# A change to a kernel

A Trainium2 kernel in raw Bass. Each change is traced through the code before it is run; then its result is given, and at the end why.

## The inputs

From the reference program:

~~~python
kernel_name = 'mk_macaron_d1_jaxref_r4_f77b80'
~~~

The reference program's inputs, by name, type and shape:

~~~text
L0_attn_x: float32 [2, 4096, 256]
L0_attn_Wq: float32 [256, 256]
L0_attn_bq: float32 [256]
L0_attn_Wk: float32 [256, 256]
L0_attn_bk: float32 [256]
L0_attn_Wv: float32 [256, 256]
L0_attn_bv: float32 [256]
L0_attn_Wo: float32 [256, 256]
L0_attn_bo: float32 [256]
L0_ffn_mix_kernel: float32 [3, 256]
L0_ffn_W1: float32 [9, 256, 64]
L0_ffn_b1: float32 [9, 64]
L0_ffn_W2: float32 [9, 64, 256]
L0_ffn_b2: float32 [9, 256]
L0_ffn_Wo1: float32 [256, 64]
L0_ffn_bo1: float32 [64]
L0_ffn_Wo2: float32 [64, 9]
L0_ffn_bo2: float32 [9]
L0_ffn_gamma: float32 [256]
L0_ffn_beta: float32 [256]
~~~

## The kernel

This version passes the check below. Parts that the changes do not touch are left out, as marked.

~~~python
import concourse.bass as bass
from concourse import mybir
from contextlib import ExitStack
F32 = mybir.dt.float32
F16 = mybir.dt.float16
BF16 = mybir.dt.bfloat16
ALU = mybir.AluOpType
ACT = mybir.ActivationFunctionType
AX = mybir.AxisListType
P = 128
B, S, D = 2, 4096, 256
NP, DM = 9, 64
DC = D // P
TT = 512
SUB = TT // P
NTT = B * S // TT
NT = S // TT
# ... lines 18 to 27 left out
EARLY = 5
# ... lines 29 to 36 left out
def macaron(nc, x, Wq, bq, Wk, bk, Wv, bv, Wo, bo, mix, W1, b1, W2, b2, Wo1, bo1, Wo2, bo2,
# ... lines 38 to 45 left out
    with ctx:
# ... lines 47 to 50 left out
        def cols(a, at, n):
            return a[:, bass.ds(at, n)]
        R1 = sb("R1", [P, RING * SUB * TT])
# ... lines 54 to 77 left out
        X = R1[:, X_AT:]
# ... lines 79 to 92 left out
        KV_hi = a2.take(S // P * D, F16)
        KV_lo = a2.take(S // P * D, F16)
# ... lines 95 to 102 left out
        rows_in = [cols(X, i * SUB * D, SUB * D) for i in range(EARLY)]
        rows_in += [a3.take(SUB * D)] * (NT - EARLY)
        xr_beside = rows_in[NT - 1]
# ... lines 106 to 182 left out
        scaled_done, xb_done, x1_done, stored = sem("scaled_done"), sem("xb_done"), sem("x1_done"), sem("stored")
# ... lines 184 to 186 left out
        a_hi, a_lo, aT_psum, aT_hi, aT_lo = sem("a_hi"), sem("a_lo"), sem("aT_psum"), sem("aT_hi"), sem("aT_lo")
        q_psum, q_hi_done, spare_free = sem("q_psum"), sem("q_hi_done"), [sem("spare_free0"), sem("spare_free1")]
        s_psum, abs_done, tri_done, max_done = sem("s_psum"), sem("abs_done"), sem("tri_done"), sem("max_done")
# ... lines 190 to 211 left out
        def blocks(eng, b, j, m):
            return within(eng, b * BLOCKS + 2 * (j * (j + 1)) + SUB * m, B * BLOCKS)
# ... lines 214 to 217 left out
        def spare(j):
            return 2 * NT - 1 if is_int(j, NT - 1) else 2 + 2 * j
# ... lines 220 to 222 left out
        KEYS = 3
        def has_keys(j):
            return not isinstance(j, int) or EARLY <= j + KEYS < NT
# ... lines 226 to 235 left out
        def is_int(j, value):
            return isinstance(j, int) and j == value
# ... lines 238 to 241 left out
        def last_step(j):
            return is_int(j, NT - 1)
# ... lines 244 to 257 left out
        def over_pairs(eng, j, pair):
# ... lines 259 to 261 left out
            if is_int(j, NT - 1):
                for m in range(1, j - 1):
                    pair(m)
            elif not is_int(j, 2):
# ... lines 266 to 318 left out
        def _(sp):
# ... lines 320 to 353 left out
            def ffn(ph, src, dst):
# ... lines 355 to 372 left out
                def store(t):
                    g = use(ph, t)
                    sp.wait_ge(x1_done, 16 * (g + 1))
# ... lines 376 to 387 left out
                for t in turns():
# ... lines 389 to 398 left out
                    elif on(t - 1):
# ... lines 400 to 404 left out
                        elif ph == 0 and t - 1 + NT - NTT < EARLY:
                            load_first(x1_t, 0, [t - 1 + NT - NTT])
            def load_first(src, i, tiles):
                for t in tiles:
                    sp.dma_start(rows4(rows_in[t]), dram_tile(src, i + t)).then_inc(f_in[t], 16)
            def attention(b):
                def load_keys(t):
                    sp.dma_start(rows4(rows_in[t]), dram_tile(x1_t, b * NT + t)).then_inc(a_in, 16)
                def load_residual(j, rows=xr):
                    s = b * NT + j
                    if rows is xr:
                        sp.wait_ge(x2_stored, 16 * (s - 1 if is_int(j, NT - 1) else s) + 1)
# ... lines 417 to 427 left out
                for t in range(EARLY + 1, NT):
                    sp.wait_ge(aT_lo, DC * (b * NT + t) + DC)
                    sp.wait_ge(a_lo, b * NT + t)
# ... lines 431 to 437 left out
                sp.wait_ge(a_lo, b * NT + NT)
# ... lines 439 to 441 left out
                sp.wait_ge(pv_done, blocks(sp, b, NT - 1, 0) + SUB)
# ... lines 443 to 446 left out
                sp.wait_ge(pv_done, blocks(sp, b, NT - 1, 1) + SUB)
                load_first(*first, range(EARLY - 1, EARLY))
                store(NT - 2, xr_beside)
                if b == B - 1:
                    sp.wait_ge(pv_done, blocks(sp, b, NT - 1, 2) + SUB)
# ... lines 452 to 464 left out
        def _(pool):
# ... lines 466 to 491 left out
            def ffn(ph):
# ... lines 493 to 499 left out
                    g.tensor_tensor(y_rstd[:, :], y_var[:, :], half[:, :], ALU.pow).then_inc(r_rstd, 1)
                def residual(t):
                    k = use(ph, t)
                    if ph == 0 and t == 0:
                        pool.wait_ge(w2_ready, 1)
                    pool.wait_ge(n_done, k + 1)
                    if k >= 1:
                        pool.wait_ge(xb_done, 16 * k)
                    g.dma_start(rows4(x_rows(t)), beta_b[:, :].unsqueeze(1).to_broadcast([P, SUB, D]),
                                accum_op=ALU.add).then_inc(xb_done, 16)
                def mixed_low(t):
                    at = use(ph, t) % XBUF * DC * TT
                    pool.wait_ge(xhi_done, use(ph, t) + 1)
                    g.tensor_tensor(cols(xlo, at, DC * TT), xm, cols(xhi, at, DC * TT), ALU.subtract)\
                        .then_inc(xlo_done, 1)
                def residual_added(t):
                    k = use(ph, t)
                    pool.wait_ge(scaled_done, k + 1)
                    pool.wait_ge(xb_done, 16 * (k + 1))
                    if k >= 1:
                        pool.wait_ge(x1_done, 16 * k)
                    g.dma_start(n_rows(t), x_rows(t), accum_op=ALU.add).then_inc(x1_done, 16)
                def row_scale(u):
                    pool.wait_ge(last_sq, u + 1)
                    g.tensor_scalar(last_var_s[:, u:u + 1], y_sq[:, u:u + 1], 1.0 / D, EPS, ALU.mult, ALU.add)\
                        .then_inc(last_eps, 1)
                    pool.wait_ge(last_eps, u + 1)
                    g.tensor_tensor(last_rstd_s[:, u:u + 1], last_var_s[:, u:u + 1], half[:, u:u + 1], ALU.pow)\
                        .then_inc(last_rstd, 1)
                def turn(t):
                    if on(t - 1) and not by_rows(ph, t - 1):
                        result_scale(t - 1)
                    if t >= 0 and mix_on(ph, t + MIX):
                        mixed_low(t + MIX)
                    if on(t) and t < NTT - 1:
                        residual(t)
                    if t == NTT - 2:
                        residual(NTT - 1)
                    if by_rows(ph, t):
                        row_scale(0)
                        row_scale(1)
                    if on(t - 1) and not by_rows(ph, t - 1) and not left_over(ph, t - 1):
                        residual_added(t - 1)
                    if by_rows(ph, t):
                        row_scale(2)
                        row_scale(3)
                    if on(t + STATS) and not early(ph, t + STATS):
                        k = use(ph, t + STATS)
                        if k >= 2:
                            pool.wait_ge(n_done, k - 1)
                        norm_scale(counted(ph, t + STATS) + 1, rows_set(ph, t + STATS),
                                   (n_var, n_eps, n_rstd, n_neg, n_shift))
                    elif first_of(ph, t):
                        first_scales(0, first_of(ph, t))
                    if on(t - 1) and left_over(ph, t - 1):
                        residual_added(t - 1)
                for t in turns():
                    turn(t)
            def attention(b):
                def key_scale(t, i):
                    if t > EARLY:
                        pool.wait_ge(a_done, b * (NT - EARLY) + t - EARLY)
                    value = b * (NT - EARLY) + t - EARLY + 1
                    norm_scale(value, i, (a_var, a_eps, a_rstd, a_neg, a_part), scale=XS)
                    wait_apart(pool, a_part, value)
                    g.tensor_scalar(shift[:, i, :], shift[:, i, :], XS * BETA, None, ALU.add).then_inc(a_shift, 1)
                def key_low(t):
# ... lines 567 to 575 stand in the diff
                    key_low(t)
                pool.wait_ge(a_done, (b + 1) * (NT - EARLY))
                first_scales(b + 1, range(EARLY))
            def first_scales(n, tiles):
                for t in tiles:
                    value, i = n * EARLY + t + 1, FIRST_SET + t
                    norm_scale(value, i, (f_var, f_eps, f_rstd, f_neg, f_shift))
                    g.tensor_scalar(key_rstd[:, t, :], rstd[:, i, :], XS, None, ALU.mult)
                    wait_apart(pool, f_shift, value)
                    g.tensor_scalar(key_shift[:, t, :], shift[:, i, :], XS, XS * BETA, ALU.mult, ALU.add)\
                        .then_inc(f_scaled, 1)
            ffn(0)
            for b in range(B):
                attention(b)
            ffn(1)
        @block.vector
        def _(dve):
            v = nc.vector
            v.memset(w2_s[:, 0:D], 0.0).then_inc(w2_cleared, 1)
            def prepare_first():
                w1h, w1l = (w[:, :, :].rearrange("p a b -> p (a b)") for w in (w1_hi, w1_lo))
                dve.wait_ge(weights_in, 16 * W1_LOADS)
                v.tensor_scalar(kmix[:, :, :], kmix[:, :, :], XS, None, ALU.mult).then_inc(kmix_ready, 1)
                v.tensor_scalar(w1h, w1_s, WS, None, ALU.mult).then_inc(w1_step, 1)
                v.tensor_scalar(b1c[:, 1:HC], b1_s[:, 1:HC], XS * WS, None, ALU.mult)
                v.tensor_scalar(b1c[DM:P, 0:1], b1_s[DM:P, 0:1], XS * WS, None, ALU.mult)
                dve.wait_ge(pool_const, POOL_CONSTS)
                v.tensor_copy(ident16[:, :], ident[:, :])
                dve.wait_ge(w1_step, 1)
                v.scalar_tensor_tensor(out=w1l, in0=w1_s, scalar=WS, in1=w1h, op0=ALU.mult, op1=ALU.subtract)\
                    .then_inc(w1_ready, 1)
                dve.wait_ge(kmix_ready, 1)
            w2h, w2l = (w[:, :, :].rearrange("p a b -> p (a b)") for w in (w2_hi, w2_lo))
            def w2_means():
                dve.wait_ge(w2_in, 16 * W2_LOADS)
                v.tensor_reduce(w2_mean[:, :], w2_s.rearrange("p (c d) -> p c d", c=HC), AX.X, ALU.add)\
                    .then_inc(w2_step, 1)
                v.tensor_scalar(gamma_b[:, :], gamma_b[:, :], 0.5, None, ALU.mult)
                v.tensor_scalar(beta_b[:, :], beta_b[:, :], 0.5, None, ALU.mult)
                dve.wait_ge(w2_step, 1)
                v.tensor_scalar(w2_mean[:, :], w2_mean[:, :], -1.0 / D, None, ALU.mult).then_inc(w2_step, 1)
            def w2_centred():
                dve.wait_ge(w2_step, 2)
                for c in range(HC):
                    ins = v.tensor_scalar(cols(w2_s, c * D, D), cols(w2_s, c * D, D), w2_mean[:, c:c + 1], None, ALU.add)
                ins.then_inc(w2_step, 1)
                dve.wait_ge(w2_step, 3)
                v.tensor_scalar(w2_last[:, :], cols(w2_s, LAST * D, D), WS, None, ALU.mult)
                v.tensor_scalar(w2h, w2_s, WS, None, ALU.mult).then_inc(w2_step, 1)
            def w2_lows():
                dve.wait_ge(w2_step, 4)
                v.scalar_tensor_tensor(out=w2l, in0=w2_s, scalar=WS, in1=w2h, op0=ALU.mult, op1=ALU.subtract)\
                    .then_inc(w2_ready, 1)
            def fold_offsets():
                dve.wait_ge(attention_weights_in, 16 * ATTENTION_LOADS)
                v.tensor_scalar(bqkv_s[:, 0:3 * DC], bqkv_s[:, 0:3 * DC], 1.0 / (D * BETA), None, ALU.mult)\
                    .then_inc(fold_step, 1)
                v.memset(wvo_hi[:, :, D:D + 8], WS / (D * BETA))
                v.memset(wvo_lo[:, :, D:D + 8], 0.0)
                dve.wait_ge(fold_step, 1)
                dve.wait_ge(fold_sums_done, 1)
                v.scalar_tensor_tensor(out=off_s[:, 0:3 * DC], in0=off_s[:, 0:3 * DC], scalar=-1.0 / D,
                                       in1=bqkv_s[:, 0:3 * DC], op0=ALU.mult, op1=ALU.add).then_inc(fold_step, 1)
            def fold_products():
                dve.wait_ge(wqk_hi_done, 1)
                v.scalar_tensor_tensor(out=wqk_lo[:, :, :].rearrange("p c d -> p (c d)"), in0=PS[:, 7, :], scalar=WS,
                                       in1=wqk_hi[:, :, :].rearrange("p c d -> p (c d)"), op0=ALU.mult,
                                       op1=ALU.subtract)
# ... lines 644 to 652 left out
                ins = v.scalar_tensor_tensor(out=wvo_lo[:, :, 0:D], in0=wvo_f, scalar=WS, in1=wvo_hi[:, :, 0:D],
                                             op0=ALU.mult, op1=ALU.subtract)
# ... lines 655 to 698 left out
            def mixed_low(ph, t):
                at = use(ph, t) % XBUF * DC * TT
                dve.wait_ge(xhi_done, use(ph, t) + 1)
                v.tensor_tensor(cols(xlo, at, DC * TT), xm, cols(xhi, at, DC * TT), ALU.subtract)\
# ... lines 703 to 716 left out
            def tile_weighted_low(s):
                dve.wait_ge(u_hi_done, s + 1)
                v.scalar_tensor_tensor(out=U_lo, in0=ps_u.rearrange("p c s -> p (c s)"), scalar=US, in1=U_hi,
                                       op0=ALU.mult, op1=ALU.subtract).then_inc(u_done, 1)
            def output(s, u, rows=xr):
                banks = last_banks if is_int(s, NTT - 1) else ps_x
# ... lines 723 to 733 left out
            def ffn(ph):
# ... lines 735 to 789 left out
                def added_sums(t):
                    dve.wait_ge(x1_done, 16 * (t + 1))
# ... lines 792 to 831 left out
                def masked_low(t, i):
                    c, n = GROUPS[i]
                    dve.wait_ge(hhi_done, groups_before(ph, t) + i + 1)
                    if c == 0:
                        v.tensor_tensor(chunk(hlo, t, 0)[0:DM, :], masked_chunk(t, 0)[DM:P, :], chunk(hhi, t, 0)[DM:P, :],
                                        ALU.subtract)
                        c, n = 1, n - 1
                    v.tensor_tensor(chunk(hlo, t, c, n), masked_chunk(t, c, n), chunk(hhi, t, c, n), ALU.subtract)\
# ... lines 840 to 917 left out
                    w2_centred()
                    mixed_low(ph, 1)
                    w2_lows()
                    sums(4)
                    before(2)
                    choose(1)
                    behind(2)
                    masked(0, 0)
                    masked(0, 1)
                    mixed_low(ph, 2)
                    masked(0, 2)
                    masked(0, 3)
                    masked_low(0, 0)
                    masked(0, 4)
                    masked_low(0, 1)
                    sums(5)
                else:
                    before(1)
                    choose(0)
                    for u in range(SUB):
                        output(NTT - 1, u)
                    behind(1)
                    for u in range(SUB):
                        output_sums(NTT - 1, u, xr)
                    mixed_low(ph, 1)
                    before(2)
                    masked(0, 0)
                    masked(0, 1)
                    behind(2)
                    choose(1)
                    masked(0, 2)
                    masked(0, 3)
                    mixed_low(ph, 2)
                    masked_low(0, 0)
                    masked(0, 4)
                    masked_low(0, 1)
                    masked_low(0, 2)
                    input_moments(5)
                for t in range(NTT + 1) if ph == 0 else range(NTT - 1):
                    turn(t)
                if ph == 1:
                    last_turns(NTT - 1)
            def attention(b):
                s_last = b * NT - 1
                def key_stats(t, i):
                    n = b * (NT - EARLY) + t - EARLY
                    dve.wait_ge(a_in, 16 * n + 16)
                    if not isinstance(t, int) or t > EARLY:
                        dve.wait_ge(a_shift, n)
                    row_sums(rows_in[NT - 1], 0, i, a_stat)
                    row_moments(i, a_stat, a_var, n + 1)
                def key_row(t, u, b=b):
                    rows = rows_in[t]
                    if u == 0:
                        dve.wait_ge(f_scaled, b * EARLY + t + 1)
                        dve.wait_ge(f_in[t], 16 * (b + 1))
                    ins = v.tensor_scalar(cols(rows, u * D, D), cols(rows, u * D, D), key_rstd[:, t, u:u + 1],
                                          key_shift[:, t, u:u + 1], ALU.mult, ALU.add)
                    if u == SUB - 1:
                        ins.then_inc(a_rows[t], 1)
                def key_rows(t):
                    for u in range(SUB):
                        key_row(t, u)
                def keyT_low(t, c, bank, b=b):
                    dve.wait_ge(aT_hi, DC * (b * NT + t) + c + 1)
                    v.tensor_tensor(cols(KT_lo, c * S + t * TT, TT), PS[:, bank + c, :],
                                    cols(KT_hi, c * S + t * TT, TT), ALU.subtract).then_inc(aT_lo, 1)
# ... lines 985 to 990 stand in the diff
                    v.scalar_tensor_tensor(out=cols(q_lo, at, TT), in0=ps_x[:, c, :], scalar=QS / (XS * WS),
                                           in1=cols(q_hi, at, TT), op0=ALU.mult, op1=ALU.subtract)\
                        .then_inc(spare_free[c], 1)
                def score_max(j, m, i, diagonal, before, ring_m):
                    n = before + i
                    lo = i * P if diagonal else 0
                    at = ring_m + i * TT + lo
                    dve.wait_ge(abs_done, n + SUB + 1)
                    if diagonal:
                        v.tensor_tensor(cols(ring, at, P), cols(ring, at, P), tri[:, :], ALU.add)\
                            .then_inc(tri_done, 1)
                        dve.wait_ge(tri_done, SUB * (b * NT + j) + i + 1)
                    if isinstance(m, int) and m == 0 and i == 0:
                        v.tensor_copy(run_max[:, :], cols(ring, at, TT)).then_inc(max_done, 1)
                    else:
                        dve.wait_ge(max_done, n)
                        v.tensor_tensor(run_max[:, lo:], run_max[:, lo:], cols(ring, at, TT - lo), ALU.max)\
                            .then_inc(max_done, 1)
                def shifted(i, diagonal, ring_n):
                    lo = i * P if diagonal else 0
                    at = ring_n + i * TT + lo
                    v.tensor_tensor(cols(ring, at, TT - lo), cols(ring, at, TT - lo), max_row[:, lo:], ALU.subtract)\
                        .then_inc(sub_done, 1)
                def p_low(i, diagonal, before):
                    lo = i * P if diagonal else 0
                    dve.wait_ge(phi_done, before + i + 1)
                    v.tensor_tensor(p_lo[:, i * TT + lo:(i + 1) * TT], pf[:, (i % 2) * TT + lo:(i % 2 + 1) * TT],
                                    p_hi[:, i * TT + lo:(i + 1) * TT], ALU.subtract).then_inc(plo_done, 1)
                def weighted_low(j):
                    tile_weighted_low(b * NT + j)
                def ahead_key_low(t, c):
                    keyT_low(t, c, ahead_key_bank(t), b + 1)
                def next_keys(m, i):
                    if m == 3 and i < SUB:
                        key_row(2, i, b + 1)
                    if m == 4 and 2 <= i < SUB:
                        ahead_key_low(0, i - 2)
                    if m == 5 and 2 <= i < SUB:
                        ahead_key_low(1, i - 2)
                    if m == 6 and i < DC:
                        q_low(0, i, b + 1)
                    if m == 6 and 2 <= i < SUB:
                        ahead_key_low(2, i - 2)
                    if m == NT - 1 and 3 <= i <= SUB:
                        q_low(1, i - 3, b + 1)
                def next_tiles(m, i):
                    if m == 5 and i == 0:
                        set_beginnings()
                        dve.wait_ge(edges_set, 3)
                    if m == 6 and 1 <= i <= 2:
                        mixed_before(1, 0, i - 1)
                    if m == 6 and i == 3:
                        mixed_behind(1, 0, 0)
                    if m == NT - 1 and i == 0:
                        mixed_behind(1, 0, 1)
                    if m == NT - 1 and i == SUB:
                        mixed_low(1, 0)
                following = next_keys if b + 1 < B else next_tiles
                def superblock(j, m, diagonal):
                    before, ring_m = blocks(dve, b, j, m), ring_at(dve, j, m)
                    return [(j, m, i, diagonal, before, ring_m) for i in range(SUB)]
                def one_by_one(j, m, diagonal):
                    return [[x] for x in superblock(j, m, diagonal)]
                def group(maxima, value, beside):
                    if value:
                        v_before, v_ring = blocks(dve, b, *value[:2]), ring_at(dve, *value[:2])
                    for i in range(SUB):
                        if value:
                            if i == 0 and is_int(value[1], 0):
# ... lines 1060 to 1063 left out
                            elif not is_int(value[1], 0):
# ... lines 1065 to 1071 left out
                def step(j):
                    s = b * NT + j
                    late = not isinstance(j, int) or j >= 2
                    if has_keys(j):
                        key_stats(j + KEYS, FIRST_SET)
                    dve.wait_ge(maxT_psum, s + 1)
                    v.tensor_reduce(max_col[:, :], rows4(ps_x[:, 0, :]), AX.X, ALU.max).then_inc(spare_free[0], 1)
                    def first(i):
                        if has_o(j) and i == 1:
                            weighted_low(j - 1)
                        if is_int(j, 0) and i == SUB:
                            for c in range(DC):
                                q_low(j + 2, c)
                    def last_pair(i):
                        if last_step(j):
                            following(NT - 2, i)
                        if has_next(j, 2):
                            if is_int(j, 1) and i in (2, 3):
                                q_low(j + 2, i - 2)
                            if not is_int(j, 1) and i < DC:
                                q_low(j + 2, i)
                        if has_keys(j) and i == 3:
                            keyT_low(j + KEYS, 0, SPARE_BANK)
                    def diagonal(i):
                        if last_step(j):
                            following(NT - 1, i)
                        if has_keys(j) and i == 0:
                            keyT_low(j + KEYS, 1, SPARE_BANK)
                        if has_o(j) and not is_int(j, NT - 1) and i >= 1:
                            output(s - 1, i - 1)
                    def first_pair(i):
                        if i == 0:
                            for u in range(SUB):
                                output_sums(s - 2, u, xr)
                        if is_int(j, NT - 2):
                            first_moments(b + 1, i)
                        if is_int(j, NT - 1):
                            for u in ((), (0, 1), (2,), (3,), ())[i]:
                                output(s - 1, u, xr_beside)
                            if i == SUB:
                                for u in range(SUB):
                                    output_sums(s - 1, u, xr_beside)
                    more, nxt = has_next(j, 1), j + 1
                    def pair(m):
                        if not more:
                            maxima = []
                        elif is_int(m, 0):
                            x = superblock(nxt, 1, False)
                            maxima = [begun[2:3], [begun[3], x[0]], x[1:3], x[3:]]
                        else:
                            maxima = one_by_one(nxt, m + 1, False)
                        group(maxima, (j, m, False), first_pair if is_int(m, 0) else
                              (lambda i: following(m, i)) if last_step(j) else lambda i: None)
                    if more:
                        begun = superblock(nxt, 0, False)
                        group([[x] for x in begun[:2]] + [[], []] if late else [[x] for x in begun], None, first)
                    else:
                        weighted_low(j - 1)
                    over_pairs(dve, j, pair)
                    if has_o(j):
                        group(one_by_one(nxt, j, False) if more else [], (j, j - 1, False), last_pair)
                    group(one_by_one(nxt, nxt, True) if more else [], (j, j, True), diagonal)
                if b == 0:
                    key_lows(0)
                    key_lows(1)
                    result_scaled(0, NTT - 2)
                    for c in range(DC):
                        q_low(0, c)
                    key_lows(2)
                    key_rows(3)
                    for c in range(DC):
                        q_low(1, c)
                    key_rows(4)
# ... lines 1145 to 1150 stand in the diff
                    weighted_low(-1)
                    for i in range(2):
                        score_max(*maxima[i])
                    output(s_last, 0)
                    output(s_last, 1)
                    score_max(*maxima[2])
                    score_max(*maxima[3])
# ... lines 1158 to 1163 stand in the diff
                        keyT_low(AHEAD_KEYS + 1, c, LATE_BANK)
                    for u in range(SUB):
                        output_sums(s_last, u, xr)
                over_steps(dve, step)
            ffn(0)
            for b in range(B):
                attention(b)
            ffn(1)
        @block.scalar
        def _(act):
            a = nc.scalar
            act.sem_inc(abs_done, SUB)
            nT_v = nT.rearrange("p (c s) -> p c s", c=DC)
            def normalised(ph, t):
                g, i = use(ph, t), rows_set(ph, t)
                if early(ph, t):
                    act.wait_ge(f_shift, B * EARLY + t + 1)
                    act.wait_ge(f_in[t], 16 * (B + 1))
                else:
                    act.wait_ge(n_shift, counted(ph, t) + 1)
                if ph == 1 and not early(ph, t):
                    act.wait_ge(x_in[t % NT], 16 * loads(ph, t))
                if t >= NT:
                    act.wait_ge(stored, 16 * (g - NT + 1))
                elif ph == 1 and t == EARLY:
                    act.wait_ge(x2_stored, 16 * NTT + 1)
                for u in range(SUB):
                    ins = a.activation(cols(n_rows(t), u * D, D), cols(x_rows(t), u * D, D), ACT.Identity,
                                       bias=shift[:, i, u:u + 1], scale=rstd[:, i, u:u + 1])
                ins.then_inc(n_done, 1)
            def transposed(ph, t):
                act.wait_ge(nT_psum, use(ph, t) + 1)
                a.activation(nT_v[:, :, bass.ds(t % NT * TT + 1, TT)], ps_n, ACT.Copy).then_inc(nT_done, 1)
            def middle(ph, t):
                g = use(ph, t)
                act.wait_ge(nT_done, g + 1)
                if g >= 1:
                    act.wait_ge(xlo_done, g)
                for c in range(DC):
                    a.activation(cols(xm, c * TT, TT), cols(nT, c * NTC + t % NT * TT + 1, TT), ACT.Copy,
                                 scale=kmix[:, c, 1:2]).then_inc(xa_done, 1)
            def x_high(ph, t):
                g = use(ph, t)
                act.wait_ge(mix_done, DC * g + DC)
                if g >= XBUF:
                    act.wait_ge(h_psum, (HC - 1) * (g - XBUF + 1))
                a.activation(cols(xhi, g % XBUF * DC * TT, DC * TT), xm, ACT.Copy).then_inc(xhi_done, 1)
            def squares(ph, t):
                g = use(ph, t)
                act.wait_ge(y_done, g + 1)
                if g >= 1:
                    act.wait_ge(r_eps, g)
                for u in range(SUB):
                    ins = a.activation(cols(square, u * D, D), cols(n_rows(t), u * D, D), ACT.Square, accum_out=y_sq[:, u:u + 1])
                ins.then_inc(sq_done, 1)
            def row_squares(t):
                act.wait_ge(r_eps, use(1, t))
                for u in range(SUB):
                    act.wait_ge(last_y, u + 1)
                    a.activation(cols(square, u * D, D), cols(n_rows(t), u * D, D), ACT.Square,
                                 accum_out=y_sq[:, u:u + 1]).then_inc(last_sq, 1)
            def first_key_rows(t):
                act.wait_ge(f_scaled, t + 1)
                act.wait_ge(f_in[t], 16)
                for u in range(SUB):
                    at = cols(rows_in[t], u * D, D)
                    ins = a.activation(at, at, ACT.Identity, bias=key_shift[:, t, u:u + 1], scale=key_rstd[:, t, u:u + 1])
                ins.then_inc(a_rows[t], 1)
            def ffn(ph):
# ... lines 1233 to 1291 left out
                def turn(t):
# ... lines 1293 to 1302 left out
                    elif last and not (ph == 0 and t == NTT):
# ... lines 1304 to 1362 left out
            def attention(b):
                def key_row(t, u, b=b):
                    rows = rows_in[t]
# ... lines 1366 to 1372 left out
                def key_rows(t):
                    rows = rows_in[t if isinstance(t, int) else NT - 1]
# ... lines 1375 to 1385 left out
                def key_high(t):
                    rows_wait(act, b, t)
                    a.activation(cols(KV_hi, t * SUB * D, SUB * D), rows_in[t if isinstance(t, int) else NT - 1],
                                 ACT.Copy).then_inc(a_hi, 1)
# ... lines 1390 to 1419 left out
                def weighted(j):
                    act.wait_ge(pv_done, blocks(act, b, j + 1, 0) + SUB)
# ... lines 1422 to 1424 left out
                def group(before, score, value, beside):
                    if before:
                        p_before, p_ring = blocks(act, b, *before[:2]), ring_at(act, *before[:2])
                    if score:
                        s_before, s_ring = blocks(act, b, *score[:2]), ring_at(act, *score[:2])
                    if value:
                        v_before, v_ring = blocks(act, b, *value[:2]), ring_at(act, *value[:2])
# ... lines 1432 to 1466 left out
                def step(j):
# ... lines 1468 to 1471 left out
                    def first(i):
                        if i == 1:
                            maxima()
                        if is_int(j, 0) and i >= 2:
                            q_high(j + 2, i - 2)
                    def first_pair(i):
# ... lines 1478 to 1480 left out
                        if has_keys(j) and i == 3:
                            key_rows(j + KEYS)
                    def last_pair(i):
                        if last_step(j):
                            following(NT - 2, i)
                        if more2:
                            if is_int(j, 1) and i in (2, 3):
                                q_high(j + 2, i - 2)
                        if has_keys(j) and i == 0:
                            key_high(j + KEYS)
                        if has_keys(j) and i >= 2:
                            keyT_high(j + KEYS, i - 2, SPARE_BANK)
                    if has_o(j):
                        weighted(j - 1)
                    if more:
                        group((j + 1, 0, False), (j + 1, 1, is_int(j, 0)), None, first)
                    else:
                        maxima()
                    over_pairs(act, j, lambda m: group((j + 1, m + 1, False) if more else None,
                                                       (j + 1, m + 2, False) if more else None,
                                                       (j, m, False), first_pair if is_int(m, 0) else
# ... lines 1502 to 1507 left out
                if b == 0:
# ... lines 1509 to 1519 left out
                    absolute(SUB - 1, True, blocks(act, b, 0, 0), ring_at(act, 0, 0))
# ... lines 1521 to 1525 left out
                else:
                    weighted(-1)
                    group(None, (0, 0, True), None, lambda i: None)
                    absolute(SUB - 1, True, blocks(act, b, 0, 0), ring_at(act, 0, 0))
# ... lines 1530 to 1546 left out
        def _(pe):
# ... lines 1548 to 1593 left out
            def hidden(ph, t, c):
# ... lines 1595 to 1600 left out
                elif before:
# ... lines 1602 to 1607 left out
            def output(s, k, u):
                banks = last_banks if is_int(s, NTT - 1) else ps_x
# ... lines 1610 to 1631 left out
            def ffn(ph):
# ... lines 1633 to 1649 left out
                def path(t, c):
# ... lines 1651 to 1654 left out
                    elif c == 0 and g >= 1:
# ... lines 1656 to 1665 left out
                    for u in range(SUB):
# ... lines 1667 to 1670 left out
                        elif c == 0:
# ... lines 1672 to 1764 left out
            def attention(b):
                def keys(t, c, bank, b=b):
                    rows_wait(pe, b, t)
                    transpose_rows(PS[:, bank + c, :], rows_in[t if isinstance(t, int) else NT - 1], c)\
# ... lines 1769 to 1785 left out
                def values(before, m, i, diagonal):
# ... lines 1787 to 1789 left out
                    for c in range(DC):
                        ins = split_product(ps_u[:, c, lo:],
                                            [((cols(KV_hi, at + c * P, P), cols(KV_lo, at + c * P, P)),
                                              (p_hi[:, i * TT + lo:(i + 1) * TT], p_lo[:, i * TT + lo:(i + 1) * TT]))],
                                            is_int(m, 0) and i == 0, i == SUB - 1, skip=True)
                    ins.then_inc(pv_done, 1)
                def group(score, value, beside):
                    if score:
                        s_before, q = blocks(pe, b, *score[:2]), (score[0] & 1) * (DC * TT)
                    if value:
                        v_before = blocks(pe, b, *value[:2])
                    if score and is_int(score[1], 0):
                        uses = 0 if is_int(score[0], 0) else 2 * score[0] - 1
# ... lines 1803 to 1817 left out
                        if i == 0:
                            keys_wait(0, b + 1)
                            pe.wait_ge(x2_done, SUB * (b * NT + NT - 1))
                        query(0, (b + 1) * SPARE, i)
                    if m == 5 and i >= 2:
                        keys(2, i - 2, ahead_key_bank(2), b + 1)
                    if m == 6 and i >= 2:
                        if i == 2:
                            keys_wait(1, b + 1)
                        query(1, (b + 1) * SPARE + 1, i - 2)
                def next_tiles(m, i):
                    if m == 4 and i == 0:
                        pe.wait_ge(x2_done, SUB * (b * NT + NT - 1))
                        transposed(1, 0)
                    if m == 5 and i == 2:
                        transposed(1, 1)
                following = next_keys if b + 1 < B else next_tiles
                def step(j):
                    s = b * NT + j
                    k = b * SPARE + spare(j)
                    if is_int(j, 0) and b >= 1:
                        pe.wait_ge(x2_done, SUB * s)
                    if has_o(j) and not is_int(j, 1):
                        pe.wait_ge(x2_done, SUB * s - SUB - 1)
                    pe.wait_ge(spare_free[0], k + 1)
                    pe.wait_ge(max_done, blocks(pe, b, j + 1, 0))
                    for u in range(SUB):
                        ins = t_.transpose(ps_x[:, 0, u * P:(u + 1) * P], run_max[:, u * P:(u + 1) * P], ident[:, :])
                    ins.then_inc(maxT_psum, 1)
                    def max_row_back():
                        if has_o(j) and not is_int(j, 1):
                            pe.wait_ge(x2_done, SUB * s - SUB)
                        pe.wait_ge(spare_free[0], k + 2)
                        pe.wait_ge(spare_free[1], k + 1)
                        for u in range(SUB):
                            ins = t_.transpose(ps_x[:, 1, u * P:(u + 1) * P], max_col[:, u:u + 1].to_broadcast([P, P]),
                                               ident[:, :])
                        ins.then_inc(maxrow_psum, 1)
                    def first(i):
                        if i == 0:
                            max_row_back()
                        if is_int(j, 0) and i >= 2:
                            query(j + 2, k + 1, i - 2)
                    def first_pair(i):
                        if has_next(j, 2) and i < DC:
                            if i == 0:
                                keys_wait(j + 2)
                            query(j + 2, k + 1, i)
                        if is_int(j, NT - 1):
                            for u in ((2,), (3,), (), ())[i]:
                                output(s - 1, k + 1, u)
                    def last_pair(i):
                        if last_step(j):
                            following(NT - 2, i)
                        if is_int(j, 1):
                            first_pair(i)
                        if has_keys(j) and i < DC:
                            pe.wait_ge(spare_free[i], k + 2 + int(has_next(j, 2)))
                            keys(j + KEYS, i, SPARE_BANK)
                        if i == SUB - 1 and not is_int(j, NT - 1):
                            if has_keys(j):
                                pe.wait_ge(aT_lo, DC * (b * NT + j + KEYS) + DC + 1)
                            output(s - 1, k + 1 + int(has_next(j, 2)), 0)
                    def diagonal(i):
                        if last_step(j):
                            following(NT - 1, i)
                        if has_o(j) and i < SUB - 1 and not is_int(j, NT - 1):
# ... lines 1885 to 1890 stand in the diff
                        max_row_back()
                    if is_int(j, 0):
# ... lines 1893 to 1899 stand in the diff
                        pe.wait_ge(a_lo, b * NT + j + 1)
                    wait_apart(pe, u_done, s + 1)
                    if is_int(j, NT - 1):
                        for u in range(2):
                            output(s - 1, k + 1, u)
                    over_pairs(pe, j, lambda m: group((j + 1, m + 2, False) if has_next(j, 1) else None, (j, m, False),
                                                      first_pair if is_int(m, 0) else
                                                      (lambda i: following(m, i)) if last_step(j) else lambda i: None))
                    if has_o(j):
                        group((j + 1, j + 1, True) if has_next(j, 1) else None, (j, j - 1, False), last_pair)
                    group((j + 2, 0, False) if has_next(j, 2) else None, (j, j, True), diagonal)
                if b == 0:
                    pe.wait_ge(y_done, NTT - 1)
                    for t in range(2):
                        for c in range(DC):
                            keys(t, c, key_bank(t))
                    pe.wait_ge(y_done, NTT)
                    pe.wait_ge(fold_done, 1)
                    pe.wait_ge(abs_done, SUB)
                    keys_wait(0)
                    for c in range(DC):
                        query(0, 0, c)
                    for c in range(DC):
                        keys(2, c, key_bank(2))
                    keys_wait(1)
                    for c in range(DC):
                        query(1, 1, c)
                    group((0, 0, True), None, lambda i: None)
                    keys_wait(2)
                    for c in range(DC):
                        keys(3, c, key_bank(3))
                    group((1, 0, False), None, lambda i: None)
                    keys_wait(3)
                    for c in range(DC):
                        keys(4, c, key_bank(4))
                else:
                    def late_outputs(i):
                        if i == 1:
                            for u in range(2, SUB):
                                output(b * NT - 1, b * SPARE + 2, u)
                    keys_wait(AHEAD_KEYS - 1)
                    group((0, 0, True), None, lambda i: None)
                    for u in range(2):
                        output(b * NT - 1, b * SPARE + 2, u)
                    group((1, 0, False), None, late_outputs)
                    for c in range(DC):
                        keys(AHEAD_KEYS, c, LATE_BANK)
                    keys_wait(AHEAD_KEYS)
                    for c in range(DC):
                        keys(AHEAD_KEYS + 1, c, LATE_BANK)
                over_steps(pe, step)
            ffn(0)
            for b in range(B):
                attention(b)
            ffn(1)
_INS = ["L0_attn_x", "L0_attn_Wq", "L0_attn_bq", "L0_attn_Wk", "L0_attn_bk", "L0_attn_Wv", "L0_attn_bv", "L0_attn_Wo",
        "L0_attn_bo", "L0_ffn_mix_kernel", "L0_ffn_W1", "L0_ffn_b1", "L0_ffn_W2", "L0_ffn_b2", "L0_ffn_Wo1",
        "L0_ffn_bo1", "L0_ffn_Wo2", "L0_ffn_bo2", "L0_ffn_gamma", "L0_ffn_beta"]
def kernel(**inputs):
    import numpy as _np
    import concourse.bacc as _bacc
    from concourse.bass_utils import run_bass_kernel_spmd as _run
    nc = _bacc.Bacc("TRN2", target_bir_lowering=False, num_devices=1)
    arrays, args = {}, []
    for name in _INS:
        a = _np.ascontiguousarray(inputs[name])
        arrays[f"in_{name}"] = a
        args.append(nc.dram_tensor(f"in_{name}", a.shape, mybir.dt.from_np(a.dtype), kind="ExternalInput").ap())
    out = nc.dram_tensor("out_0", (B, S, D), F32, kind="ExternalOutput").ap()
    macaron(nc, *args, out)
    r = _run(nc, [arrays], core_ids=[0])
    return r.results[0]["out_0"]
~~~

## The check

Each version is built for the chip and then run in the instruction-level simulator with its race detector on. The run must end, and the outputs must be finite and agree with the reference within bounds. A version can fail by a data race, a semaphore race, a deadlock, NaN or inf, wrong values, a read of memory that it has not written, or a refusal by the build. The simulator fills memory that was never written with NaN and refuses most reads of bytes that still belong to an earlier tile.

## Change 1, to the kernel above

~~~diff
--- before.py
+++ after.py
@@ -567,9 +567,8 @@
                     pool.wait_ge(a_hi, b * NT + t + 1)
                     g.tensor_tensor(cols(KV_lo, t * SUB * D, SUB * D), rows_in[t], cols(KV_hi, t * SUB * D, SUB * D),
                                     ALU.subtract).then_inc(a_lo, 1)
-                if b == 0:
-                    pool.wait_ge(x1_done, 16 * NTT)
-                for t in range(EARLY):
+                for t in range(1, EARLY):
+                    pool.wait_ge(max_done, blocks(pool, b, 2 if t < EARLY - 1 else 3, 0))
                     key_low(t)
                 for t in range(EARLY, NT):
                     key_scale(t, FIRST_SET)
@@ -985,6 +984,10 @@
                 def key_lows(t):
                     for c in range(DC):
                         keyT_low(t, c, key_bank(t))
+                def rows_low(t):
+                    dve.wait_ge(a_hi, b * NT + t + 1)
+                    v.tensor_tensor(cols(KV_lo, t * SUB * D, SUB * D), rows_in[t], cols(KV_hi, t * SUB * D, SUB * D),
+                                    ALU.subtract).then_inc(a_lo, 1)
                 def q_low(j, c, b=b):
                     dve.wait_ge(q_hi_done, DC * (b * NT + j) + c + 1)
                     at = (j & 1) * (DC * TT) + c * TT
@@ -1145,6 +1148,7 @@
                     result_scaled(0, NTT - 1)
                     group(one_by_one(0, 0, True), None, lambda i: None)
                     key_lows(3)
+                    rows_low(0)
                     key_lows(4)
                 else:
                     maxima = superblock(0, 0, True)
@@ -1158,6 +1162,7 @@
                     key_rows(AHEAD_KEYS + 1)
                     output(s_last, 2)
                     output(s_last, 3)
+                    rows_low(0)
                     for c in range(DC):
                         keyT_low(AHEAD_KEYS, c, LATE_BANK)
                     for c in range(DC):
@@ -1885,6 +1890,8 @@
                             if has_keys(j) and i == 0:
                                 keys_wait(j + KEYS)
                             output(s - 1, k + 1 + int(has_next(j, 2)), i + 1)
+                    if is_int(j, 2):
+                        pe.wait_ge(a_lo, b * NT + EARLY - 1)
                     if has_next(j, 1):
                         group((j + 1, 1, is_int(j, 0)), None, first)
                     else:
@@ -1893,7 +1900,7 @@
                         keys_wait(EARLY - 1)
                         pe.wait_ge(a_lo, b * NT + 1)
                     elif is_int(j, 1):
-                        pe.wait_ge(a_lo, b * NT + EARLY - 1)
+                        pe.wait_ge(a_lo, b * NT + 2)
                     elif is_int(j, 2):
                         pe.wait_ge(a_lo, b * NT + EARLY)
                     elif isinstance(j, int) and j >= EARLY:
~~~

### Trace

**Step 1. The hunks in order.**
- Pool `attention(b)`: removes `if b == 0: pool.wait_ge(x1_done, 16 * NTT)`. The loop now runs over tiles 1..4. Each tile first waits on `max_done` at `blocks(pool, b, 2, 0)` (tiles 1-3) or `blocks(pool, b, 3, 0)` (tile 4).
- DVE: new helper `rows_low(t)`. It waits on `a_hi`, reads `rows_in[t]` and `KV_hi`, writes `KV_lo` and increments `a_lo`.
- DVE, b = 0: `rows_low(0)` goes between `key_lows(3)` and `key_lows(4)`.
- DVE, b = 1: `rows_low(0)` goes after `output(s_last, 3)` and before `keyT_low(AHEAD_KEYS, ...)`.
- PE `step(2)`: a new wait `a_lo >= b*NT + 4` before `group((3, 1, ...))`.
- PE `step(1)`: the wait drops from `b*NT + 4` to `b*NT + 2`.

**Step 2. Numbers.** NT = 8, NTT = 16, EARLY = 5. The formula is `b*BLOCKS + 2*j*(j+1) + 4*m`, so `blocks(.,0,2,0)` = 12 and `blocks(.,0,3,0)` = 24. The next batch adds BLOCKS. The file's other uses are consistent with a whole batch of 2*8*9 = 144.

**Step 3. Are operands and names legal?** `rows_low` is a `tensor_tensor` on SBUF with the same operands Pool used: `rows_in[0]`, `KV_hi` and `KV_lo`. All start on the same partition, so two SBUF inputs in different quadrants do not arise. No PSUM is touched. The names `b`, `NT`, `a_hi` and `a_lo` are in scope, and `blocks` takes an engine as its first argument. There is no new allocation.

**Step 4. Do values read each KV_lo tile only after it is written?**
- Step 0 uses tile 0: wait `a_lo >= 1`, met by DVE.
- Step 1 uses tiles 0 and 1: the wait is now 2, which is enough.
- Step 2 uses tiles 0..2: wait 4 at its start, then 5.
- Steps 3 and 4 use tiles 3 and 4, covered by 5.
- Steps 5..7 keep `j + 1`.

Every value read has its count.

**Step 5. `a_lo` now has two incrementing engines. Can Pool's tile 1 supply count 1?** Pool's tile 1 needs `max_done >= 12`. The first four maxima come from `group(one_by_one(0, 0, True), ...)`, and the next eight come in `over_steps`, after `rows_low(0)` in DVE's stream. The Trainium skill's TensorE page calls the VectorE queue strict FIFO, and its VectorE page says the next op starts once the pipe empties. The passing code also signals a run of DVE writes by the last one only (`ins.then_inc(w2_step, 1)`). Count 1 is therefore always DVE's, and Pool gives 2..8.

At b = 1, DVE's increment must be the ninth. Before it come `weighted_low(-1)` and the four `output(s_last, ...)`. They depend on PE's step 7, which waited `a_lo >= 8`. Pool's next increment needs `max_done >= 156`, after `rows_low(0)` of b = 1. The order is total.

**Step 6. Do the new waits form a cycle?** `max_done` 12 needs scores (1,0) and (1,1). PE issues (1,1) in step 0 ahead of its value work, and step 1 of PE already waits for 12 before its transposes. Pool then finishes tile 1 and PE passes `a_lo >= 2`. `max_done` 24 needs (2,2), scored in PE step 1 in `group((j + 1, j + 1, True) ...)`. PE step 2 already waits for 24 only after the new `a_lo >= 4`?

**Step 7. Correction of order.** In `step`, the waits on `spare_free[0]` and `max_done` at 24 and the max transposes come first; `a_lo >= 4` follows them. Pool tiles 1..3 need only 12, so 4 is reachable. Tile 4 needs 24, already reached, so `a_lo >= 5` is reachable. No cycle among these.

**Step 8. `rows_in[0..4]` lie in `X = R1[:, X_AT:]`, and R1 also appears to be the score ring. Does a late key_low read a row block the ring has overwritten?** `ring_at`, RING and X_AT are left out. What the waits reveal: one superblock is 4*512 fp32 = 8 KiB and one row tile is 4*256 fp32 = 4 KiB, so a slot covers two tiles. Superblocks number (3,0) = 6, (3,1) = 7, (3,2) = 8. The old `a_lo >= 5` stood just before (3,2). That suits tiles {0,1} under slot 6, {2,3} under 7 and {4,5} under 8. In the new code (3,0) follows `a_lo >= 2`, (3,1) follows 4 and (3,2) follows 5. Each slot is freed in time under this layout; the layout itself is inferred.

**Step 9. What did the removed `x1_done >= 256` protect?** Tile 15's accumulating DMA reads `x_rows(15)` and writes `n_rows(15)`. If `x_rows(15)` sits in the upper X slots, the ring reaches it at (3,2) or (3,3). A new chain is needed. DVE step 2 runs `key_stats(5)` with `dve.wait_ge(a_in, 16*n+16)` before the `tensor_reduce` that increments `spare_free[0]`. PE's `max_row_back` waits on that count inside `group((3,1))`, before (3,2). `a_in` comes from SP's load, after its ffn stores, which wait on `x1_done`. Some SP lines are omitted, yet the printed order supports this.

**Step 10. Could KV_lo itself overlie what that DMA touches?** KV_lo is live together with the whole ring, so it should not lie in X. If it lay over `n_rows(15)`, the old wait would not have covered SP's store reading those bytes, so that overlap is unlikely. Older FFN users of the bytes (hidden products) precede `result_scaled(0, NTT - 1)`, which is ahead of both `rows_low(0)` and any `max_done` of 12. Exact addresses are in omitted lines.

**Step 11. Can DVE hang on `a_hi` in `rows_low(0)`?** At b = 0, PE `keys(4)` waits for `keys_wait(3)`, fed by `key_lows(3)` just before. ACT can therefore reach `key_high(0)` whether that stands before or after its tile 4 copy. At b = 1, PE's `keys(AHEAD_KEYS + 1)` waits for `keyT_low(AHEAD_KEYS)`, now behind `rows_low(0)`. A cycle would need ACT to copy AHEAD_KEYS + 1 before `key_high(0)`. ACT's lines there are left out, so this is the exposed place; nothing printed shows that order.

**Step 12. Reuse at b = 1.** DVE overwrites KV_lo tile 0 after `weighted_low(-1)` and the outputs, which follow ACT's `pv_done` wait on the last superblock, so PE's reads are finished. `rows_in[0]` is ready because `key_high` does `rows_wait` before raising `a_hi`. SP reloads it only after `a_lo >= b*NT + NT`, which counts DVE's increment too.

**Step 13. Weighing.** Printed lines order the values, the counts and the ring reuse. The riskiest new access is Pool's late read of `rows_in[1..4]` beside the ring, closed by PE's `a_lo` waits at 2, 4 and 5. What remains is ACT's unseen order at b = 1 and the unseen layout. The forecast is a pass.

Verdict before the run: it passes the check (chance of passing: 80 in 100).

### Result

The version passed the check. It also gave the right result on a Trainium2 chip.

## Why change 1 passed

A near version failed with a data race:

~~~text
RaceCondition: Single-core race (core 0)
WRITE(R1) without proper synchronization with prior op READ(R1) which is Pool instruction #193, but this WRITE is only synchronized with Pool instructions through #192.
Prior Instruction I-1136 :  PL TensorTensor wait:S[a_hi]>=3 out=[dt.float16@R2_set+26624:[[32768, 128], [1, 1024]]] in=[dt.float32@R1_set+14336:[[20480, 128], [1, 1024]], dt.float16@R2_set+18432:[[32768, 128], [1, 1024]]] op=AluOpType.subtract  update:S[a_lo]++1
[cut]
~~~

From that version to this one:

~~~diff
--- before.py
+++ after.py
@@ -569,5 +569,5 @@
                                     ALU.subtract).then_inc(a_lo, 1)
                 for t in range(1, EARLY):
-                    pool.wait_ge(max_done, blocks(pool, b, 2 if t < KEYS else KEYS, 0))
+                    pool.wait_ge(max_done, blocks(pool, b, 2 if t < EARLY - 1 else 3, 0))
                     key_low(t)
                 for t in range(EARLY, NT):
@@ -1891,4 +1891,6 @@
                                 keys_wait(j + KEYS)
                             output(s - 1, k + 1 + int(has_next(j, 2)), i + 1)
+                    if is_int(j, 2):
+                        pe.wait_ge(a_lo, b * NT + EARLY - 1)
                     if has_next(j, 1):
                         group((j + 1, 1, is_int(j, 0)), None, first)
@@ -1898,6 +1900,8 @@
                         keys_wait(EARLY - 1)
                         pe.wait_ge(a_lo, b * NT + 1)
-                    elif is_int(j, 1) or is_int(j, 2):
-                        pe.wait_ge(a_lo, b * NT + j + 1)
+                    elif is_int(j, 1):
+                        pe.wait_ge(a_lo, b * NT + 2)
+                    elif is_int(j, 2):
+                        pe.wait_ge(a_lo, b * NT + EARLY)
                     elif isinstance(j, int) and j >= EARLY:
                         pe.wait_ge(a_lo, b * NT + j + 1)
@@ -1911,6 +1915,4 @@
                     if has_o(j):
                         group((j + 1, j + 1, True) if has_next(j, 1) else None, (j, j - 1, False), last_pair)
-                    if is_int(j, 2):
-                        pe.wait_ge(a_lo, b * NT + EARLY)
                     group((j + 2, 0, False) if has_next(j, 2) else None, (j, j, True), diagonal)
                 if b == 0:
~~~

The risky place is the reuse of R1. Pool now reads `rows_in[1..4]` late, while scores fill the ring.

The near message fixes the layout. R1 has 20480 elements per partition, ten superblocks of 2048. The Pool read with `a_hi` >= 3 is tile 2, at element 14336, so tile 0 starts at 12288. Superblock (3,0), number 6, then covers tiles 0 and 1; (3,1) covers tiles 2 and 3; (3,2) covers tile 4. `ring_at` is not printed, but this fits the reported conflict.

In the near version PE entered `group((j + 1, 1, is_int(j, 0)), None, first)` of step 2, which scores (3,1), with only `a_lo` >= 2 behind it. The write to those R1 bytes was ordered only through Pool #192, not #193. The writer is not named; likely it is ACT's absolute-value pass. This version puts `pe.wait_ge(a_lo, b * NT + EARLY - 1)`, count 4, before that group, so tiles 1 to 3 are read first. Count 5 now comes before `over_pairs`, where (3,2) is scored; the near version had only 3 there and waited for 5 later. The near message does not show that second gap.

The rule comes from code and message: the reader of a row tile must have signalled before its ring slot is refilled. The original kernel had 4 in step 1 and 5 in step 2.

The trace in hindsight. The forecast was right. Step 8 decided it: its slots 6, 7 and 8 over tiles {0,1}, {2,3} and {4,5} match offset 14336 in the message, and its waits 2, 4 and 5 are those that matter. Step 5's counts also recompute: 12 and 156 for Pool, DVE's increment first or ninth.



Steps 8, 9, 10 and 11 leaned on left-out lines: the layout, SP's load order, the FFN addresses and ACT's order in the second batch. The message places `KV_lo` in R2, apart from the ring in R1. The pass shows that no deadlock arises from `rows_low(0)` ahead of `keyT_low(AHEAD_KEYS, ...)`, and that the checker found no race after the `x1_done` wait was removed.

To carry over. When a reader of a buffer that doubles as ring slots is delayed, map each ring write to the tiles beneath it and check that the reader's count for those tiles is waited for before the group that leads to the write, not merely before the values are used.
